# A change to a kernel

A Trainium2 kernel in raw Bass. Each change is traced through the code before it is run; then its result is given, and at the end why.

## The inputs

From the reference program:

~~~python
kernel_name = 'mk_conv_attn_hybrid_d2_conv_nchw128_r4_519542'
~~~

The reference program's inputs, by name, type and shape:

~~~text
x: float32 [8, 32, 16, 16]
L0_conv_offset_w: float32 [18, 32, 3, 3]
L0_conv_offset_b: float32 [18]
L0_conv_weight: float32 [32, 32, 3, 3]
L0_conv_bias: float32 [32]
L1_attn_W_in: float32 [32, 128]
L1_attn_W_delta: float32 [64, 64]
L1_attn_W_B: float32 [64, 64]
L1_attn_W_C: float32 [64, 64]
L1_attn_W_out: float32 [64, 32]
L1_attn_A: float32 [64, 64]
L1_attn_D: float32 [64]
L1_ffn_ffn_w1: float32 [33, 19, 32, 128]
L1_ffn_ffn_b1: float32 [33, 19, 128]
L1_ffn_ffn_w2: float32 [33, 19, 128, 32]
L1_ffn_ffn_b2: float32 [33, 19, 32]
L1_ffn_wq: float32 [33, 19, 32, 32]
L1_ffn_wk: float32 [33, 19, 32, 32]
L1_ffn_wv: float32 [33, 19, 32, 32]
L1_ffn_wo: float32 [33, 19, 32, 32]
L1_ffn_attn_mask: bool [33, 19]
L1_ffn_ffn_mask: bool [33, 19]
~~~

## The kernel

This version passes the check below. Parts that the changes do not touch are left out, as marked.

~~~python
from contextlib import ExitStack
import concourse.bass as bass
from concourse import mybir
B, C, HW = 8, 32, 256
SIDE = 16
PAIRS, HALVES = 4, 2
TAPS = 9
OFFS = 2 * TAPS
DI = 64
LAYERS, OPS, HID = 33, 19, 128
TOK = HALVES * HW
SEQ = PAIRS * HW
GN_EPS = 1e-5
BANK = 512
GROUPS, PER = 4, 16
def columns(sizes):
    at, out = 0, {}
    for name, size in sizes:
        out[name] = (at, at + size)
        at += size
    return out, at
CONST, CONST_W = columns([("offset_b", 1), ("conv_b", 1), ("level", SIDE), ("ident", 128),
                          ("centre", 128), ("pairs", PAIRS), ("onehot", HALVES * (2 * PER - 1)), ("grid", TOK)])
SSM, SSM_W = columns([("w_xs", PAIRS * DI), ("w_delta", 128), ("w_b", 128), ("w_c", 128),
                      ("w_gate", PAIRS * HALVES * 128), ("w_out", HALVES * C), ("a", DI)])
def hybrid_kernel(nc, x, const, offset_w, conv_w, ssm_w, spread_w, masks, steps, w_attn, w_up, w_down, out):
    f32, bf16, i32, u32, u8 = (mybir.dt.float32, mybir.dt.bfloat16, mybir.dt.int32, mybir.dt.uint32, mybir.dt.uint8)
    ALU = mybir.AluOpType
    ACT = mybir.ActivationFunctionType
    AX = mybir.AxisListType
    SCALE = 1.0 / C ** 0.5
    ctx = ExitStack()
    with ctx:
        def sb(name, shape, dt=f32):
            return ctx.enter_context(nc.sbuf_tensor(name, shape, dt))
        def sem(name):
            return ctx.enter_context(nc.semaphore(name))
# ... lines 38 to 51 left out
        t2 = sb("t2", [128, TOK])
# ... lines 53 to 59 left out
        fin = sb("fin", [128, TOK])
# ... lines 61 to 69 left out
        def region(phase, n):
            a = used[phase]
            used[phase] = a + n
            assert used[phase] <= 31 * 1024
            return pool[:, a:a + n]
        PADDED = SIDE + 2
        HATS = 8 * 6 * SIDE
# ... lines 77 to 95 left out
        wat = region("ffn", 128)
        wup = region("ffn", HID + 4)[:, 0:HID + 1]
        wdn = region("ffn", C + 4)[:, 0:C + 1]
# ... lines 99 to 105 left out
        hid = region("ffn", PAIRS * TOK).rearrange("p (q n) -> p q n", q=PAIRS)
# ... lines 107 to 111 left out
        tab = sb("tab", [1, OPS * 3 * LAYERS])
        cand = sb("cand", [1, 3 * LAYERS])
        best = sb("best", [1, 4])
        cur = sb("cur", [1, 1])
        ctl = sb("ctl", [1, 4], i32)
        first_hid = sb("first_hid", [128, 1])
        ps = ctx.enter_context(nc.psum_tensor("ps", [128, 8 * BANK], f32))
        def bank(i, n=1):
            return ps[:, i * BANK:(i + n) * BANK]
        SLOTS = 3
        def on_pool(e):
            return e % GROUPS == GROUPS - 1 and e < DI - 1
        def on_dve_upto(e):
            return sum(not on_pool(i) for i in range(e + 1))
        def slot(e):
            return bank(2 + 2 * ((e + 2) % SLOTS), 2)
# ... lines 128 to 153 left out
        eps_set = sem("eps_set")
        late_scanned, late_prod_ready = sem("late_scanned"), sem("late_prod_ready")
        h_ready, row_done, ctl_step, ctl_words, ctl_ready, ctl_read, held = map(
            sem, ["h_ready", "row_done", "ctl_step", "ctl_words", "ctl_ready", "ctl_read", "held"])
        w_attn_in, w_up_in, w_down_in = sem("w_attn_in"), sem("w_up_in"), sem("w_down_in")
        bd_ready, qkv_done, qv_ready, k_ready, score_done, max_ready, exp_done, probT_done, probT_ready = map(
            sem, ["bd_ready", "qkv_done", "qv_ready", "k_ready", "score_done", "max_ready", "exp_done", "probT_done",
                  "probT_ready"])
        pv_done, ri_wide_ready, ri_turn_done, ri_turned_ready, head_ready, attn_out, attn_step = map(
            sem, ["pv_done", "ri_wide_ready", "ri_turn_done", "ri_turned_ready", "head_ready", "attn_out", "attn_step"])
        relu_table, exp_table = sem("relu_table"), sem("exp_table")
        up_done, act_relu, down_done, step_over = map(sem, ["up_done", "act_relu", "down_done", "step_over"])
        first_up_done, first_relu = sem("first_up_done"), sem("first_relu")
        fin_ready = [sem(f"fin_ready{half}") for half in range(HALVES)]
        out_stored = sem("out_stored")
        block = ctx.enter_context(nc.Block())
        ROWS = 3
        def sampling_chunk(eng, it, j):
            eng.wait_ge(hat_ready, it + 1)
            if it:
                eng.wait_ge(samp_turned, 6 * (it - 1) + 2 * j + 2)
            now = hat[:, it, :, 2 * j:2 * j + 2, :]
            eng.tensor_tensor(samp[j].rearrange("p c (y x) -> p c y x", y=SIDE),
                              now[:, :, 0, :].unsqueeze(3).broadcast_to([128, 8, SIDE, SIDE]),
                              now[:, :, 1, :].unsqueeze(2).broadcast_to([128, 8, SIDE, SIDE]),
                              ALU.mult).then_inc(samp_made[j], 1)
        def column_half(c):
            return slice(c * BANK, (c + 1) * BANK)
        def turn_bank(q):
            return 4 if q == PAIRS - 1 else 2
        def hold(eng, semaphore, value):
            eng.wait_ge(semaphore, value)
            eng.sem_inc(held, 1)
        def load_control(eng, regs):
            eng.load(regs, ctl[0:1, 0:4])
            eng.sem_inc(ctl_read, 1)
        def store(eng, half):
            eng.dma_start(out[half], fin[:, half * HW:(half + 1) * HW]).then_inc(out_stored, 16)
        def control_registers(eng, tag):
            return [eng.alloc_register(f"{tag}_{n}") for n in ("layer", "op", "attn", "ffn")]
        def counters(eng, tag):
            regs = [eng.alloc_register(f"{tag}_{n}") for n in ("steps", "attns", "ffns")]
            for r in regs:
                eng.reg_mov(r, 0)
            return regs
        @block.sync
        def _(sp):
            for half in range(HALVES):
                sp.dma_start(xq[:, half * HW:(half + 1) * HW], x[half]).then_inc(x_in, 16)
            sp.dma_start(offw[:, :], offset_w).then_inc(offw_in, 16)
            sp.dma_start(cst[:, :], const).then_inc(const_in, 16)
            sp.dma_start(convw[:, :], conv_w).then_inc(convw_in, 16)
            sp.dma_start(ssmw[:, :], ssm_w).then_inc(ssmw_in, 16)
            sp.dma_start(spread[:, :], spread_w).then_inc(spread_in, 16)
            sp.dma_start(mask8[:, :], masks).then_inc(ctl_in, 16)
            sp.dma_start(stepno[:, :], steps).then_inc(ctl_in, 16)
            for p, groups in ((0, (0, 1)), (1, (0, 1)), (2, (0, 1)), (0, (2,)), (1, (2,)), (2, (2,)),
                              (0, (3,)), (1, (3,)), (2, (3,))):
                sp.wait_ge(part_ready[p], 2)
                for g in groups:
                    sp.dma_start(stack[32 * p:32 * p + 32, g * SEQ:(g + 1) * SEQ],
                                 pieces[p][32 * g:32 * g + 32, :]).then_inc(stack_in[g], 16)
            regs = control_registers(sp, "sp")
            steps_done, _, _ = counters(sp, "sp")
            layer, op = regs[0], regs[1]
            sp.wait_ge(ctl_ready, 1)
            load_control(sp, regs)
            with sp.While(lambda: sp.snap(layer) < LAYERS):
                with sp.If(sp.snap(steps_done) > 0):
                    hold(sp, step_over, sp.snap(steps_done))
                sp.reg_add(steps_done, steps_done, 1)
                at = sp.snap(sp.snap(layer) * OPS + sp.snap(op), min_val=0, max_val=LAYERS * OPS - 1)
                sp.dma_start(wup, w_up[bass.ds(at, 1), :, :].rearrange("o c n -> (o c) n").unsqueeze(0)
                             .broadcast_to([PAIRS, C, HID + 1])).then_inc(w_up_in, 16)
                sp.dma_start(wdn, w_down[bass.ds(at, 1), :, :].rearrange("o c n -> (o c) n")).then_inc(w_down_in, 16)
                hold(sp, w_up_in, sp.snap(steps_done) * 16)
                hold(sp, w_down_in, sp.snap(steps_done) * 16)
                hold(sp, ctl_ready, sp.snap(steps_done) + 1)
                load_control(sp, regs)
            sp.wait_ge(fin_ready[0], 1)
            store(sp, 0)
            sp.wait_ge(out_stored, 16 * HALVES)
        @block.gpsimd
        def _(pool_e):
            pool_e.memset(ones[:, :], 1.0).then_inc(table_input, 1)
            pool_e.memset(eps[:, :], GN_EPS).then_inc(eps_set, 1)
            pool_e.memset(zero_bf[:, :], 0.0).then_inc(zero_set, 1)
            pool_e.memset(xpad, 0.0).then_inc(pad_zeroed, 1)
            pool_e.memset(wbd[:, :, :], 0.0).then_inc(wbd_zeroed, 1)
            pool_e.wait_ge(spread_in, 16)
            pool_e.tensor_copy(picks[:, :].rearrange("p (j b d) -> p b j d", j=PER, b=HALVES),
                               spread[:, :].rearrange("p (b j) -> p b j", b=HALVES).unsqueeze(3)
                               .broadcast_to([96, HALVES, PER, DI])).then_inc(picks_ready, 1)
            pool_e.wait_ge(const_in, 16)
            onehot = part["onehot"].rearrange("p (b w) -> p b w", b=HALVES)
            pool_e.tensor_copy(chosen[:, 0:2 * PER - 1], onehot[:, 0, :]).then_inc(chosen_ready, 1)
            pool_e.tensor_copy(chosen[:, 2 * PER - 1:], onehot[:, 1, PER - 1:]).then_inc(chosen_ready, 1)
            pool_e.tensor_copy(row0_picks[:, :].rearrange("p (k d) -> p k d", k=GROUPS * HALVES),
                               ident.rearrange("p (k j) -> p k j", j=PER)[:, :, 0].unsqueeze(2)
                               .broadcast_to([128, GROUPS * HALVES, DI])).then_inc(row0_picks_ready, 1)
            for it in range(HALVES * ROWS):
                sampling_chunk(pool_e, it, 2)
            pool_e.wait_ge(c_ready, 1)
            def product(e):
                j, g = divmod(e, GROUPS)
                if j >= 2:
                    pool_e.wait_ge(prod_summed, j - 1)
                pool_e.wait_ge(scanned, e + 1)
                return prod[GROUPS * (j % 2) + g], state[e % GROUPS]
            def added(j):
                e = GROUPS * j + GROUPS - 1
                pool_e.wait_ge(delta_copied, j + 1)
                if j:
                    pool_e.wait_ge(scanned, e - GROUPS + 1)
                pool_e.tensor_tensor(dbx[e % GROUPS], bx, delta_wide[j % 2], ALU.mult).then_inc(pool_dbx_ready, 1)
            pool_e.wait_ge(bx_ready, 1)
            for e in range(DI - 2):
                j, g = divmod(e, GROUPS)
                to, of = product(e)
                pool_e.tensor_tensor(to, of, cn, ALU.mult).then_inc(prod_ready, 1)
                if g == 0 and j < PER - 1:
                    added(j)
            to, of = product(DI - 2)
            for c in range(2):
                pool_e.tensor_tensor(to[:, column_half(c)], of[:, column_half(c)], cn[:, column_half(c)],
                                     ALU.mult).then_inc(late_prod_ready, 1)
        @block.scalar
        def _(act):
            def bring_in(function, n):
                act.activation(unused[:, 0:1], ones[:, :], function).then_inc(act_step, 1)
                act.wait_ge(act_step, n)
# ... lines 285 to 287 left out
            act.wait_ge(gn_var, 2)
            act.activation(gsd[:, :], mv[:, :, 1], ACT.Sqrt, bias=eps[:, :]).then_inc(gn_sd, 1)
            def evacuate_filters(n):
                half, side = divmod(n, 2)
                for two in range(2):
                    act.wait_ge(z_done, 2 * n + two + 1)
                    act.activation(zs[:, half, 2 * two:2 * two + 2, side, :], bank(3 + 2 * two, 2)
                                   .rearrange("p (q k) -> p q k", q=2)[:, :, 0:TAPS * C], ACT.Copy).then_inc(z_ready, 1)
            def hats(i):
                act.wait_ge(hat_abs, i + 1)
                v = hat[:, i, :, :, :].rearrange("p c o y -> p (c o y)")
                act.activation(v, v, ACT.Relu, bias=1.0, scale=-1.0).then_inc(hat_ready, 1)
            evacuate_filters(0)
            evacuate_filters(1)
# ... lines 302 to 316 left out
            def layer_norm(n):
                act.wait_ge(ln_cen, n + 1)
                act.activation(sq[:, :], bank(1), ACT.Square).then_inc(ln_sq, 1)
                act.wait_ge(ln_var, n + 1)
                act.activation(root[:, :], bank(2)[:, 0:16], ACT.Sqrt, bias=eps[:, :]).then_inc(ln_sd, 1)
            layer_norm(0)
            act.wait_ge(xs_done, 1)
# ... lines 324 to 334 left out
            def copy_delta(e):
                j = e // GROUPS
                act.wait_ge(delta_spread, e + 1)
                if j >= 2:
                    act.wait_ge(pool_dbx_ready, j - 1)
                act.activation(delta_wide[j % 2], slot(e), ACT.Copy).then_inc(delta_copied, 1)
            for e in range(DI):
# ... lines 342 to 345 left out
                if on_pool(e):
                    act.wait_ge(delta_copied, j + 1)
                else:
                    act.wait_ge(dbx_ready, on_dve_upto(e))
                act.activation(decay[:, :, 1:HW], decay[:, :, 1:HW], ACT.Exp,
                               scale=wt["a"][:, PER * g + j:PER * g + j + 1]).then_inc(da_ready, 1)
                act.activation(decay[:, :, 0], zero_bf[:, 0:PAIRS], ACT.Copy).then_inc(da_ready, 1)
            act.wait_ge(gate_in_done, 1)
            act.activation(gate, slot(DI - 3), ACT.Silu).then_inc(gate_ready, 1)
            bring_in(ACT.Sqrt, 3)
            layer_norm(1)
            regs = control_registers(act, "act")
            steps_done, attns, ffns = counters(act, "act")
            act.wait_ge(ctl_ready, 1)
            load_control(act, regs)
            with act.While(lambda: act.snap(regs[0]) < LAYERS):
                act.reg_add(steps_done, steps_done, 1)
                with act.If(act.snap(regs[2]) > 0):
                    a = act.snap(attns)
                    at = act.snap(act.snap(regs[0]) * OPS + act.snap(regs[1]), min_val=0, max_val=LAYERS * OPS - 1)
                    act.dma_start(wat, w_attn[bass.ds(at, 1), :, :].rearrange("o c n -> (o c) n").unsqueeze(0)
                                  .broadcast_to([PAIRS, C, 128])).then_inc(w_attn_in, 16)
                    act.activation(unused[:, 1:2], ones[:, :], ACT.Exp).then_inc(exp_table, 1)
                    act.wait_ge(exp_table, a + 1)
                    act.wait_ge(qkv_done, 3 * a + 1)
                    act.activation(qs, bank(0), ACT.Copy).then_inc(qv_ready, 1)
                    act.wait_ge(qkv_done, 3 * a + 3)
                    act.activation(vs, bank(2), ACT.Copy).then_inc(qv_ready, 1)
                    for q in range(PAIRS):
                        act.wait_ge(max_ready, PAIRS * a + q + 1)
                        if q >= 2:
                            act.wait_ge(probT_done, PAIRS * a + q - 1)
                        for c in range(4):
                            i = 4 * q + c
                            act.activation(es[q % 2][:, c, :], bank(4 + 2 * (q % 2), 2)[:, c * HW:(c + 1) * HW],
                                           ACT.Exp, bias=nm[:, i:i + 1], scale=SCALE,
                                           accum_out=sm[:, i:i + 1]).then_inc(exp_done, 1)
                    act.wait_ge(ri_turn_done, a + 1)
                    act.activation(ri_turned, bank(1), ACT.Copy).then_inc(ri_turned_ready, 1)
                    act.reg_add(attns, attns, 1)
                with act.If(act.snap(regs[3]) > 0):
                    f = act.snap(ffns)
                    act.activation(unused[:, 2:3], ones[:, :], ACT.Relu).then_inc(relu_table, 1)
                    act.wait_ge(relu_table, f + 1)
                    act.wait_ge(w_down_in, act.snap(steps_done) * 16)
                    for q in range(PAIRS):
                        act.wait_ge(up_done, PAIRS * f + q + 1)
                        act.activation(hid[:, q, :], bank(4 + q), ACT.Relu, bias=wdn[:, C:C + 1]).then_inc(act_relu, 1)
                    act.wait_ge(down_done, f + 1)
                    act.activation(h[:, :], bank(0), ACT.Identity, bias=wup[:, HID:HID + 1]).then_inc(h_ready, 1)
                    act.reg_add(ffns, ffns, 1)
                hold(act, h_ready, 1 + act.snap(attns) + act.snap(ffns))
                act.sem_inc(step_over, 1)
                hold(act, ctl_ready, act.snap(steps_done) + 1)
                load_control(act, regs)
            act.wait_ge(fin_ready[1], 1)
            store(act, 1)
        @block.vector
        def _(dve):
            made = [0]
            def step(ins):
                ins.then_inc(dve_step, 1)
                made[0] += 1
            def settle():
                dve.wait_ge(dve_step, made[0])
            dve.wait_ge(x_in, 16 * HALVES)
            for half in range(HALVES):
                step(dve.bn_stats(stats[:, half, :], xq[:, half * HW:(half + 1) * HW]))
# ... lines 414 to 430 left out
            dve.wait_ge(const_in, 16)
            dve.scalar_tensor_tensor(off, bank(2), part["offset_b"], part["grid"], ALU.add, ALU.add)\
               .then_inc(off_ready, 1)
            def distances(i):
                kk, half = divmod(i, HALVES)
                pos = bank(1)[:, half * HW:(half + 1) * HW].rearrange("p (c o) -> p c o", c=8)[:, :, 6 * kk:6 * kk + 6]
                v = hat[:, i, :, :, :]
                dve.tensor_tensor(v, pos.unsqueeze(3).broadcast_to([128, 8, 6, SIDE]),
                                  part["level"].unsqueeze(1).unsqueeze(1).broadcast_to([128, 8, 6, SIDE]),
                                  ALU.subtract).then_inc(hat_diff, 1)
                dve.wait_ge(hat_diff, i + 1)
                flat = v.rearrange("p c o y -> p (c o y)")
                dve.scalar_tensor_tensor(flat, flat, -1.0, flat, ALU.mult, ALU.max).then_inc(hat_abs, 1)
            dve.wait_ge(offT_done, 1)
            for half in range(HALVES):
# ... lines 446 to 451 left out
            dve.wait_ge(conv_done, 1)
            dve.tensor_scalar(t1[:, :], bank(0), part["conv_b"], None, ALU.add).then_inc(ln_in, 1)
            def layer_norm(n, dst):
                dve.wait_ge(ln_sq, n + 1)
                step(dve.tensor_copy(cen[:, :], bank(1)))
                dve.wait_ge(ln_sd, n + 1)
                step(dve.reciprocal(inv[:, :], root[:, :]))
                settle()
                dve.tensor_copy(inv_wide[:, :].rearrange("p (k c) -> p k c", k=16),
                                inv[:, :].unsqueeze(2).broadcast_to([128, 16, C])).then_inc(ln_inv, 1)
                dve.wait_ge(ln_turned, n + 1)
                return dve.tensor_tensor(dst[:, :], cen[:, :], bank(2), ALU.mult)
# ... lines 464 to 486 left out
            def added(e):
                dve.wait_ge(delta_spread, e + 1)
                if e >= GROUPS:
                    dve.wait_ge(scanned, e - GROUPS + 1)
                dve.tensor_tensor(dbx[e % GROUPS], bx, slot(e), ALU.mult).then_inc(dbx_ready, 1)
            def scan(e):
                if on_pool(e):
                    dve.wait_ge(pool_dbx_ready, e // GROUPS + 1)
                else:
                    dve.wait_ge(dbx_ready, on_dve_upto(e))
                dve.wait_ge(da_ready, 2 * e + 2)
                if e >= GROUPS:
                    dve.wait_ge(prod_ready, e - GROUPS + 1)
                dve.tensor_tensor_scan(state[e % GROUPS], slot(e), dbx[e % GROUPS], 0.0, ALU.mult, ALU.add)\
                   .then_inc(scanned, 1)
            added(0)
# ... lines 503 to 509 left out
            for c in range(2):
                dve.tensor_tensor_scan(state[-1][:, column_half(c)], slot(DI - 1)[:, column_half(c)],
                                       dbx[-1][:, column_half(c)], 0.0, ALU.mult, ALU.add).then_inc(late_scanned, 1)
                dve.wait_ge(late_scanned, c + 1)
                dve.wait_ge(prod_summed, PER - 2)
# ... lines 515 to 522 left out
            for half in range(HALVES):
                ins = dve.tensor_tensor(t2[:, half * HW:(half + 1) * HW], t1[:, half * HW:(half + 1) * HW],
                                        bank(2)[:, half * HW:(half + 1) * HW], ALU.add)
                if half:
                    ins.then_inc(ln_in, 1)
                else:
                    step(ins)
            settle()
            layer_norm(1, h).then_inc(h_ready, 1)
            regs = control_registers(dve, "dve")
            steps_done, attns, ffns = counters(dve, "dve")
            op_reg = dve.alloc_register("dve_chosen")
            def next_step(n):
                hold(dve, row_done, n + 1)
                c = 6 * n
                row = bank(3)[0:1, 0:OPS]
                dve.max(top[:, :], row).then_inc(ctl_step, 1)
                hold(dve, ctl_step, c + 1)
                dve.max_index(idx[:, :], top[:, :], row).then_inc(ctl_step, 1)
                hold(dve, ctl_step, c + 2)
                dve.load([op_reg], idx[0:1, 0:1])
                op = dve.snap(op_reg, min_val=0, max_val=OPS - 1)
                v = cand[:, :].rearrange("p (s l) -> p s l", s=3)
                dve.scalar_tensor_tensor(v, stepno[:, 0:LAYERS].unsqueeze(1).broadcast_to([1, 3, LAYERS]), cur[:, 0:1],
                                         tab[:, bass.ds(op * (3 * LAYERS), 3 * LAYERS)]
                                         .rearrange("p (s l) -> p s l", s=3), ALU.is_gt, ALU.mult).then_inc(ctl_step, 1)
                dve.wait_ge(ctl_step, c + 3)
                dve.tensor_reduce(best[:, 0:3], v, AX.X, ALU.max).then_inc(ctl_step, 1)
                dve.wait_ge(ctl_step, c + 4)
                dve.tensor_scalar(cur[:, :], best[:, 0:1], -1.0, float(LAYERS), ALU.mult, ALU.add).then_inc(ctl_step, 1)
                dve.wait_ge(ctl_read, 3 * n + 1)
                dve.tensor_scalar(ctl[:, 2:4], best[:, 1:3], best[:, 0:1], None, ALU.is_equal).then_inc(ctl_step, 1)
            def publish(n):
                dve.tensor_copy(ctl[:, 1:2], idx[:, 0:1]).then_inc(ctl_words, 1)
                dve.wait_ge(ctl_step, 6 * n + 5)
                dve.tensor_copy(ctl[:, 0:1], cur[:, :]).then_inc(ctl_words, 1)
                dve.wait_ge(ctl_words, 2 * n + 2)
                dve.wait_ge(ctl_step, 6 * n + 6)
                dve.sem_inc(ctl_ready, 1)
                dve.load(regs, ctl[0:1, 0:4])
            dve.sem_inc(ctl_read, 1)
            next_step(0)
            publish(0)
            with dve.While(lambda: dve.snap(regs[0]) < LAYERS):
                dve.reg_add(steps_done, steps_done, 1)
                with dve.If(dve.snap(regs[2]) > 0):
                    a = dve.snap(attns)
                    dve.wait_ge(w_attn_in, 16 * a + 16)
                    dve.wait_ge(wbd_zeroed, 1)
                    for q in range(PAIRS):
                        s = slice(C * q, C * q + C)
                        dve.tensor_copy(wbd[s, :, s], wat[s, :].rearrange("p (w n) -> p w n", w=4))\
                           .then_inc(bd_ready, 1)
                    dve.wait_ge(qkv_done, 3 * a + 2)
                    dve.tensor_copy(ks, bank(1)).then_inc(k_ready, 1)
                    chain = [0]
                    def attention_step(ins):
                        ins.then_inc(attn_step, 1)
                        chain[0] += 1
                        dve.wait_ge(attn_step, 5 * a + chain[0])
                    def maxima(q):
                        dve.wait_ge(score_done, PAIRS * a + q + 1)
                        m = slice(4 * q, 4 * q + 4)
                        attention_step(dve.tensor_reduce(mx[:, m], bank(4 + 2 * (q % 2), 2)
                                                         .rearrange("p (c k) -> p c k", c=4), AX.X, ALU.max))
                        dve.tensor_scalar(nm[:, m], mx[:, m], -SCALE, None, ALU.mult).then_inc(max_ready, 1)
                    def turned(q):
                        dve.wait_ge(probT_done, PAIRS * a + q + 1)
                        dve.tensor_copy(pt[q % 2], bank(turn_bank(q), 2)).then_inc(probT_ready, 1)
# ... lines 592 to 599 left out
                    dve.tensor_copy(ri_wide.rearrange("p (c q d) -> p c q d", c=4, q=PAIRS),
                                    ri.rearrange("p (q c) -> p c q", q=PAIRS).unsqueeze(3)
                                    .broadcast_to([128, 4, PAIRS, C])).then_inc(ri_wide_ready, 1)
                    turned(PAIRS - 1)
                    dve.wait_ge(ri_turned_ready, a + 1)
                    dve.wait_ge(pv_done, a + 1)
                    dve.tensor_tensor(ot, bank(0), ri_turned, ALU.mult).then_inc(head_ready, 1)
                    dve.wait_ge(attn_out, a + 1)
                    dve.tensor_copy(h[:, :], bank(1)).then_inc(h_ready, 1)
                    dve.reg_add(attns, attns, 1)
                with dve.If(dve.snap(regs[3]) > 0):
                    f = dve.snap(ffns)
                    dve.wait_ge(w_down_in, dve.snap(steps_done) * 16)
                    dve.wait_ge(first_up_done, f + 1)
                    dve.tensor_scalar(first_hid[:, :], bank(1)[:, 0:1], wdn[:, C:C + 1], 0.0, ALU.add, ALU.max)\
                       .then_inc(first_relu, 1)
                    dve.reg_add(ffns, ffns, 1)
                k = dve.snap(steps_done)
                next_step(k)
                publish(k)
            hold(dve, h_ready, 1 + dve.snap(attns) + dve.snap(ffns))
            for half in range(HALVES):
                cols = slice(half * HW, (half + 1) * HW)
                dve.tensor_tensor(fin[:, cols], t2[:, cols], h[:, cols], ALU.add).then_inc(fin_ready[half], 1)
        @block.tensor
        def _(pe):
            def quad(q):
                return slice(C * q, C * q + C)
            def offset_taps(taps):
                for t in taps:
                    dy, dx = divmod(t, 3)
                    ins = pe.matmul(bank(2), offw[:, t * 128:(t + 1) * 128], xpad[:, :, dy:dy + SIDE, dx:dx + SIDE],
                                    start=t == 0, stop=t == TAPS - 1)
                return ins
            def filters(n):
                half, side = divmod(n, 2)
                for q in range(PAIRS):
                    if n > 1 and q == 0:
                        keep_warm(4)
                    if n and q % 2 == 0:
                        pe.wait_ge(z_ready, 2 * n - 1 + q // 2)
                    px = xn[quad(q), half * HW + side * 128:half * HW + side * 128 + 128]
                    ins = pe.matmul(bank(3 + q)[:, 0:TAPS * C], px, convw[quad(q), :], start=True, stop=True)
                    if q % 2:
                        ins.then_inc(z_done, 1)
            def keep_warm(n, at=7):
                for _ in range(n):
                    pe.matmul(bank(at), zero_bf[:, 0:128], zero_bf[:, :], start=True, stop=True)
            pe.wait_ge(zero_set, 1)
            keep_warm(12)
# ... lines 650 to 662 left out
            pe.wait_ge(x_in, 16 * HALVES)
            pe.matmul(bank(0), ident, xq[:, :], start=True, stop=False)
            pe.wait_ge(z_ready, 8)
            def turn(it, j):
                pe.wait_ge(samp_made[j], it + 1)
                for side in range(2):
# ... lines 669 to 671 left out
                    for q in range(2):
                        for hh in range(2):
                            for t in range(2):
                                at = q * BANK + hh * HW + t * 128
                                ins = pe.transpose(bank(2 + 2 * (s % 3), 2)[:, at:at + 128],
                                                   samp[j][:, 4 * t + 2 * side + q, hh * 128:hh * 128 + 128], ident)
                    ins.then_inc(samp_turned, 1)
            def tap_sum(it, j):
                kk, half = divmod(it, HALVES)
                k = 3 * kk + j
                pe.wait_ge(turned_ready, 6 * it + 2 * j + 2)
                for hh in range(2):
                    for q in range(PAIRS):
                        ins = pe.matmul(bank(0)[quad(q), half * HW:(half + 1) * HW],
                                        zs[:, half, q, hh, k * C:(k + 1) * C],
                                        sampT[j][:, q, hh, :], start=False, stop=False)
                ins.then_inc(chunk_summed, 1)
# ... lines 689 to 693 left out
            tap_sum(*chunks[-1])
            pe.matmul(bank(0), zero_bf[:, 0:128], zero_bf[:, :], start=False, stop=True).then_inc(conv_done, 1)
            def layer_norm(n, src):
                pe.wait_ge(ln_in, n + 1)
                pe.matmul(bank(1), part["centre"], src[:, :], start=True, stop=True).then_inc(ln_cen, 1)
                keep_warm(4)
                pe.wait_ge(ln_sq, n + 1)
# ... lines 701 to 709 left out
            layer_norm(0, t1)
            def project(at, weights, inc):
                for c in range(2):
                    pe.matmul(bank(at + c), weights, xs[:, column_half(c)], start=True, stop=True).then_inc(inc, 1)
            pe.wait_ge(ssmw_in, 16)
            pe.wait_ge(ln_out, 1)
# ... lines 716 to 721 left out
            def gate_input(q):
                for half in range(HALVES):
                    at = (HALVES * q + half) * 128
                    ins = pe.matmul(slot(DI - 3)[:, q * HW:(q + 1) * HW], wt["w_gate"][:, at:at + 128],
                                    tn[:, half * HW:(half + 1) * HW], start=half == 0, stop=half == 1)
                return ins
# ... lines 728 to 733 left out
            def spread_row0(g):
                for p in range(3):
                    for c in range(2):
                        if g == 0:
                            pe.wait_ge(part_ready[p], c + 1)
                        ins = pe.matmul(slot(g)[:, column_half(c)], row0_picks[:, g * 128:(g + 1) * 128],
                                        pieces[p][:, column_half(c)], start=p == 0, stop=p == 2)
                ins.then_inc(delta_spread, 1)
            def spread_delta(e):
# ... lines 743 to 754 left out
                for c in range(2):
                    ins = pe.matmul(slot(e)[:, column_half(c)], picks[:, j * 128:(j + 1) * 128],
                                    stack[0:96, g * SEQ + c * BANK:g * SEQ + (c + 1) * BANK], start=True, stop=True)
                ins.then_inc(delta_spread, 1)
            def add_products(j, c):
                for g in range(GROUPS):
                    ins = pe.matmul(bank(c)[quad(g), :], chosen[:, PER - 1 - j:3 * PER - 1 - j],
                                    prod[GROUPS * (j % 2) + g][:, column_half(c)], start=False, stop=j == PER - 1)
                return ins
            for e in range(DI):
                spread_delta(e)
                j, g = divmod(e, GROUPS)
                if e == 2:
                    pe.wait_ge(bx_ready, 1)
                    for c in range(2):
                        pe.matmul(bank(c), zero_bf[:, 0:128], zero_bf[:, :], start=True, stop=False)
                    pe.wait_ge(chosen_ready, 2)
                if j and g == 3:
# ... lines 773 to 786 left out
            for q in range(PAIRS):
                pe.wait_ge(gated_ready, q // 2 + 1)
                for half in range(HALVES):
                    ins = pe.matmul(bank(2)[quad(q), half * HW:(half + 1) * HW],
                                    wt["w_out"][:, half * C:(half + 1) * C],
                                    gated[:, q * HW:(q + 1) * HW], start=True, stop=True)
            ins.then_inc(mix_done, 1)
            layer_norm(1, t2)
            regs = control_registers(pe, "pe")
            steps_done, attns, ffns = counters(pe, "pe")
            def first_token(n):
                pe.wait_ge(h_ready, n)
                pe.matmul(bank(3)[0:1, 0:32], h[:, 0:1], ident[:, 0:C], start=True, stop=True).then_inc(row_done, 1)
            first_token(1)
            keep_warm(14)
            pe.wait_ge(ctl_ready, 1)
            load_control(pe, regs)
            with pe.While(lambda: pe.snap(regs[0]) < LAYERS):
                pe.reg_add(steps_done, steps_done, 1)
                keep_warm(10)
                with pe.If(pe.snap(regs[2]) > 0):
                    a = pe.snap(attns)
                    keep_warm(9)
                    pe.wait_ge(bd_ready, PAIRS * a + PAIRS)
                    pe.wait_ge(h_ready, 1 + a + pe.snap(ffns))
                    for w in range(2):
                        pe.matmul(bank(w), wbd[:, w, :], h[:, :], start=True, stop=True).then_inc(qkv_done, 1)
                    for c in range(4):
                        ins = pe.matmul(bank(2)[:, c * 128:(c + 1) * 128], h[:, c * 128:(c + 1) * 128], wbd[:, 2, :],
                                        start=True, stop=True)
                    ins.then_inc(qkv_done, 1)
                    pe.wait_ge(qv_ready, 2 * a + 1)
                    pe.wait_ge(k_ready, a + 1)
                    def scores(q):
                        if q >= 2:
                            pe.wait_ge(exp_done, 16 * a + 4 * q - 4)
                        for half in range(HALVES):
                            for t in range(2):
                                c0 = half * HW + t * 128
                                ins = pe.matmul(bank(4 + 2 * (q % 2) + half)[:, t * HW:(t + 1) * HW],
                                                qs[quad(q), c0:c0 + 128], ks[quad(q), half * HW:(half + 1) * HW],
                                                start=True, stop=True)
                        ins.then_inc(score_done, 1)
                    def turn_probabilities(q):
                        pe.wait_ge(exp_done, 16 * a + 4 * q + 4)
                        if 0 < q < PAIRS - 1:
                            pe.wait_ge(probT_ready, PAIRS * a + q)
                        for half in range(HALVES):
                            for kt in range(2):
                                for t in range(2):
                                    at = ((half * 2 + kt) * 2 + t) * 128
                                    ins = pe.transpose(bank(turn_bank(q), 2)[:, at:at + 128],
                                                       es[q % 2][:, 2 * half + t, kt * 128:kt * 128 + 128], ident)
                        ins.then_inc(probT_done, 1)
                    def values_times_probabilities(q0):
                        pe.wait_ge(probT_ready, PAIRS * a + q0 + 2)
                        for half in range(HALVES):
                            for kt in range(2):
                                for q in (q0, q0 + 1):
                                    v0 = (2 * half + kt) * 128 + C * q
                                    ins = pe.matmul(bank(0)[quad(q), half * HW:(half + 1) * HW], vs[:, v0:v0 + C],
                                                    pt[q % 2][:, (2 * half + kt) * HW:(2 * half + kt + 1) * HW],
                                                    start=kt == 0, stop=kt == 1)
                        return ins
# ... lines 851 to 859 left out
                    turn_probabilities(3)
                    pe.wait_ge(ri_wide_ready, a + 1)
                    for c in range(4):
                        ins = pe.transpose(bank(1)[:, c * 128:(c + 1) * 128], ri_wide[:, c * 128:(c + 1) * 128], ident)
                    ins.then_inc(ri_turn_done, 1)
                    values_times_probabilities(2).then_inc(pv_done, 1)
                    keep_warm(4)
                    pe.wait_ge(head_ready, a + 1)
                    pe.matmul(bank(1), wbd[:, 3, :], ot, start=True, stop=True).then_inc(attn_out, 1)
                    keep_warm(4)
                    pe.reg_add(attns, attns, 1)
                with pe.If(pe.snap(regs[3]) > 0):
                    f = pe.snap(ffns)
                    pe.wait_ge(w_up_in, pe.snap(steps_done) * 16)
                    pe.wait_ge(h_ready, 1 + pe.snap(attns) + f)
                    pe.matmul(bank(1)[:, 0:1], wup[quad(0), 0:HID], h[quad(0), 0:1], start=True, stop=True)\
                      .then_inc(first_up_done, 1)
                    for q in range(PAIRS):
                        pe.matmul(bank(4 + q), wup[quad(q), 0:HID], h[quad(q), :], start=True, stop=True)\
                          .then_inc(up_done, 1)
                    pe.wait_ge(w_down_in, pe.snap(steps_done) * 16)
                    pe.wait_ge(first_relu, f + 1)
                    pe.matmul(bank(3)[0:1, 0:C], first_hid[:, :], wdn[:, 0:C], start=True, stop=False)
                    pe.matmul(bank(3)[0:1, 0:C], wup[quad(0), HID:HID + 1], ident[quad(0), 0:C], start=False, stop=True)\
                      .then_inc(row_done, 1)
                    for q in range(PAIRS):
                        pe.wait_ge(act_relu, PAIRS * f + q + 1)
                        ins = pe.matmul(bank(0)[quad(q), :], wdn[:, 0:C], hid[:, q, :], start=True, stop=True)
                    ins.then_inc(down_done, 1)
                    pe.reg_add(ffns, ffns, 1)
                with pe.If(pe.snap(regs[3]) < 1):
                    first_token(1 + pe.snap(attns) + pe.snap(ffns))
                keep_warm(6)
                hold(pe, ctl_ready, pe.snap(steps_done) + 1)
                load_control(pe, regs)
def _constants(np):
    level = np.arange(SIDE, dtype=np.float32)
    grid = np.zeros((PAIRS, C, HALVES, SIDE, SIDE), np.float32)
    for k in range(TAPS):
        kh, kw = divmod(k, 3)
# ... lines 900 to 905 left out
    for half in range(HALVES):
        onehot[half, :, half, PER - 1] = 1.0
    return {"pairs": pairs, "onehot": onehot.reshape(128, -1), "level": np.tile(level, (128, 1)),
            "ident": np.eye(128, dtype=np.float32), "centre": centre,
            "grid": grid.reshape(128, TOK)}
def _packed(np, where, width, parts):
    out = np.zeros((128, width), np.float32)
    for name, (a, b) in where.items():
        out[:, a:b] = parts[name]
    return out
def kernel(**inputs):
# ... lines 917 to 921 left out
    def quad_rows(a):
        return np.tile(a, (PAIRS, 1))
    def block_diagonal(a, n):
        out = np.zeros((n, a.shape[0], n, a.shape[1]), a.dtype)
        for i in range(n):
            out[i, :, i] = a
        return out.reshape(n * a.shape[0], n * a.shape[1])
    def group_columns(a):
        bd = block_diagonal(a, HALVES).reshape(128, HALVES, GROUPS, PER)
        return bd.transpose(0, 2, 1, 3).reshape(128, 128)
# ... lines 932 to 941 left out
    for half in range(HALVES):
# ... lines 943 to 945 left out
    for half in range(HALVES):
        w_gate[:, half, :, half] = w_in[:, DI:].reshape(C, GROUPS, PER)
    ssm = {"w_xs": block_diagonal(w_in[:, :DI], PAIRS), "w_delta": group_columns(g["L1_attn_W_delta"]),
           "w_b": block_diagonal(g["L1_attn_W_B"], HALVES), "w_c": block_diagonal(g["L1_attn_W_C"], HALVES),
           "w_gate": block_diagonal(w_gate.reshape(C, -1), PAIRS),
           "w_out": w_out.reshape(128, HALVES * C), "a": np.tile(g["L1_attn_A"].T, (HALVES, 1))}
# ... lines 952 to 954 left out
    w_attn = np.concatenate([g[f"L1_ffn_{w}"].reshape(n, C, C) for w in ("wq", "wk", "wv", "wo")], axis=2)
    w_up = np.concatenate([g["L1_ffn_ffn_w1"].reshape(n, C, HID), g["L1_ffn_ffn_b2"].reshape(n, C, 1)], axis=2)
    w_down = np.concatenate([g["L1_ffn_ffn_w2"].reshape(n, HID, C), g["L1_ffn_ffn_b1"].reshape(n, HID, 1)], axis=2)
    arrays = {
# ... lines 959 to 962 left out
        "spread_dram": np.tile(np.eye(32, dtype=np.float32), (3, 1)).astype(ml_dtypes.bfloat16),
# ... lines 964 to 968 left out
    aps = [nc.dram_tensor(k, a.shape, mybir.dt.from_np(a.dtype), kind="ExternalInput").ap() for k, a in arrays.items()]
    out = nc.dram_tensor("out_dram", (B, C, HW), mybir.dt.float32, kind="ExternalOutput").ap()
# ... lines 971 to 975 left out
~~~

## The check

Each version is built for the chip and then run in the instruction-level simulator with its race detector on. The run must end, and the outputs must be finite and agree with the reference within bounds. A version can fail by a data race, a semaphore race, a deadlock, NaN or inf, wrong values, a read of memory that it has not written, or a refusal by the build. The simulator fills memory that was never written with NaN and refuses most reads of bytes that still belong to an earlier tile.

## Change 1, to the kernel above

~~~diff
--- before.py
+++ after.py
@@ -163,7 +163,7 @@
             sem, ["pv_done", "ri_wide_ready", "ri_turn_done", "ri_turned_ready", "head_ready", "attn_out", "attn_step"])
         relu_table, exp_table = sem("relu_table"), sem("exp_table")
         up_done, act_relu, down_done, step_over = map(sem, ["up_done", "act_relu", "down_done", "step_over"])
-        first_up_done, first_relu = sem("first_up_done"), sem("first_relu")
+        first_up_done, first_relu, dve_relu = sem("first_up_done"), sem("first_relu"), sem("dve_relu")
         fin_ready = [sem(f"fin_ready{half}") for half in range(HALVES)]
         out_stored = sem("out_stored")
         block = ctx.enter_context(nc.Block())
@@ -214,15 +214,22 @@
                     sp.dma_start(stack[32 * p:32 * p + 32, g * SEQ:(g + 1) * SEQ],
                                  pieces[p][32 * g:32 * g + 32, :]).then_inc(stack_in[g], 16)
             regs = control_registers(sp, "sp")
-            steps_done, _, _ = counters(sp, "sp")
+            steps_done, attns, _ = counters(sp, "sp")
             layer, op = regs[0], regs[1]
             sp.wait_ge(ctl_ready, 1)
             load_control(sp, regs)
             with sp.While(lambda: sp.snap(layer) < LAYERS):
+                at = sp.snap(sp.snap(layer) * OPS + sp.snap(op), min_val=0, max_val=LAYERS * OPS - 1)
+                with sp.If(sp.snap(regs[2]) > 0):
+                    with sp.If(sp.snap(attns) > 0):
+                        hold(sp, bd_ready, sp.snap(attns) * PAIRS)
+                    sp.dma_start(wat, w_attn[bass.ds(at, 1), :, :].rearrange("o c n -> (o c) n").unsqueeze(0)
+                                 .broadcast_to([PAIRS, C, 128])).then_inc(w_attn_in, 16)
+                    sp.reg_add(attns, attns, 1)
                 with sp.If(sp.snap(steps_done) > 0):
                     hold(sp, step_over, sp.snap(steps_done))
+                    hold(sp, fin_ready[1], sp.snap(steps_done) + 1)
                 sp.reg_add(steps_done, steps_done, 1)
-                at = sp.snap(sp.snap(layer) * OPS + sp.snap(op), min_val=0, max_val=LAYERS * OPS - 1)
                 sp.dma_start(wup, w_up[bass.ds(at, 1), :, :].rearrange("o c n -> (o c) n").unsqueeze(0)
                              .broadcast_to([PAIRS, C, HID + 1])).then_inc(w_up_in, 16)
                 sp.dma_start(wdn, w_down[bass.ds(at, 1), :, :].rearrange("o c n -> (o c) n")).then_inc(w_down_in, 16)
@@ -230,7 +237,7 @@
                 hold(sp, w_down_in, sp.snap(steps_done) * 16)
                 hold(sp, ctl_ready, sp.snap(steps_done) + 1)
                 load_control(sp, regs)
-            sp.wait_ge(fin_ready[0], 1)
+            hold(sp, fin_ready[0], sp.snap(steps_done) + 1)
             store(sp, 0)
             sp.wait_ge(out_stored, 16 * HALVES)
         @block.gpsimd
@@ -362,9 +369,6 @@
                 act.reg_add(steps_done, steps_done, 1)
                 with act.If(act.snap(regs[2]) > 0):
                     a = act.snap(attns)
-                    at = act.snap(act.snap(regs[0]) * OPS + act.snap(regs[1]), min_val=0, max_val=LAYERS * OPS - 1)
-                    act.dma_start(wat, w_attn[bass.ds(at, 1), :, :].rearrange("o c n -> (o c) n").unsqueeze(0)
-                                  .broadcast_to([PAIRS, C, 128])).then_inc(w_attn_in, 16)
                     act.activation(unused[:, 1:2], ones[:, :], ACT.Exp).then_inc(exp_table, 1)
                     act.wait_ge(exp_table, a + 1)
                     act.wait_ge(qkv_done, 3 * a + 1)
@@ -388,17 +392,18 @@
                     act.activation(unused[:, 2:3], ones[:, :], ACT.Relu).then_inc(relu_table, 1)
                     act.wait_ge(relu_table, f + 1)
                     act.wait_ge(w_down_in, act.snap(steps_done) * 16)
-                    for q in range(PAIRS):
+                    for q in range(1, PAIRS):
                         act.wait_ge(up_done, PAIRS * f + q + 1)
                         act.activation(hid[:, q, :], bank(4 + q), ACT.Relu, bias=wdn[:, C:C + 1]).then_inc(act_relu, 1)
                     act.wait_ge(down_done, f + 1)
+                    act.wait_ge(fin_ready[1], act.snap(steps_done))
                     act.activation(h[:, :], bank(0), ACT.Identity, bias=wup[:, HID:HID + 1]).then_inc(h_ready, 1)
                     act.reg_add(ffns, ffns, 1)
                 hold(act, h_ready, 1 + act.snap(attns) + act.snap(ffns))
                 act.sem_inc(step_over, 1)
                 hold(act, ctl_ready, act.snap(steps_done) + 1)
                 load_control(act, regs)
-            act.wait_ge(fin_ready[1], 1)
+            hold(act, fin_ready[1], act.snap(steps_done) + 1)
             store(act, 1)
         @block.vector
         def _(dve):
@@ -532,6 +537,7 @@
             regs = control_registers(dve, "dve")
             steps_done, attns, ffns = counters(dve, "dve")
             op_reg = dve.alloc_register("dve_chosen")
+            had_ffn = dve.alloc_register("dve_had_ffn")
             def next_step(n):
                 hold(dve, row_done, n + 1)
                 c = 6 * n
@@ -563,8 +569,15 @@
             dve.sem_inc(ctl_read, 1)
             next_step(0)
             publish(0)
+            def sums_with_residual():
+                for half in range(HALVES):
+                    cols = slice(half * HW, (half + 1) * HW)
+                    dve.tensor_tensor(fin[:, cols], t2[:, cols], h[:, cols], ALU.add).then_inc(fin_ready[half], 1)
+            dve.wait_ge(h_ready, 1)
+            sums_with_residual()
             with dve.While(lambda: dve.snap(regs[0]) < LAYERS):
                 dve.reg_add(steps_done, steps_done, 1)
+                dve.reg_mov(had_ffn, regs[3])
                 with dve.If(dve.snap(regs[2]) > 0):
                     a = dve.snap(attns)
                     dve.wait_ge(w_attn_in, 16 * a + 16)
@@ -613,14 +626,21 @@
                     dve.wait_ge(first_up_done, f + 1)
                     dve.tensor_scalar(first_hid[:, :], bank(1)[:, 0:1], wdn[:, C:C + 1], 0.0, ALU.add, ALU.max)\
                        .then_inc(first_relu, 1)
+                    dve.wait_ge(up_done, PAIRS * f + 1)
+                    dve.tensor_scalar(hid[:, 0, :], bank(4), wdn[:, C:C + 1], 0.0, ALU.add, ALU.max).then_inc(dve_relu, 1)
                     dve.reg_add(ffns, ffns, 1)
                 k = dve.snap(steps_done)
                 next_step(k)
                 publish(k)
-            hold(dve, h_ready, 1 + dve.snap(attns) + dve.snap(ffns))
-            for half in range(HALVES):
-                cols = slice(half * HW, (half + 1) * HW)
-                dve.tensor_tensor(fin[:, cols], t2[:, cols], h[:, cols], ALU.add).then_inc(fin_ready[half], 1)
+                with dve.If(dve.snap(had_ffn) > 0):
+                    dve.wait_ge(down_done, dve.snap(ffns))
+                    for half in range(HALVES):
+                        cols = slice(half * HW, (half + 1) * HW)
+                        dve.scalar_tensor_tensor(fin[:, cols], bank(0)[:, cols], wup[:, HID:HID + 1], t2[:, cols],
+                                                 ALU.add, ALU.add).then_inc(fin_ready[half], 1)
+                with dve.If(dve.snap(had_ffn) < 1):
+                    dve.wait_ge(h_ready, 1 + dve.snap(attns) + dve.snap(ffns))
+                    sums_with_residual()
         @block.tensor
         def _(pe):
             def quad(q):
@@ -809,6 +829,7 @@
                     keep_warm(9)
                     pe.wait_ge(bd_ready, PAIRS * a + PAIRS)
                     pe.wait_ge(h_ready, 1 + a + pe.snap(ffns))
+                    pe.wait_ge(fin_ready[1], pe.snap(steps_done))
                     for w in range(2):
                         pe.matmul(bank(w), wbd[:, w, :], h[:, :], start=True, stop=True).then_inc(qkv_done, 1)
                     for c in range(4):
@@ -874,16 +895,24 @@
                     pe.wait_ge(h_ready, 1 + pe.snap(attns) + f)
                     pe.matmul(bank(1)[:, 0:1], wup[quad(0), 0:HID], h[quad(0), 0:1], start=True, stop=True)\
                       .then_inc(first_up_done, 1)
-                    for q in range(PAIRS):
+                    def up(q):
                         pe.matmul(bank(4 + q), wup[quad(q), 0:HID], h[quad(q), :], start=True, stop=True)\
                           .then_inc(up_done, 1)
+                    up(0)
+                    up(1)
                     pe.wait_ge(w_down_in, pe.snap(steps_done) * 16)
                     pe.wait_ge(first_relu, f + 1)
                     pe.matmul(bank(3)[0:1, 0:C], first_hid[:, :], wdn[:, 0:C], start=True, stop=False)
                     pe.matmul(bank(3)[0:1, 0:C], wup[quad(0), HID:HID + 1], ident[quad(0), 0:C], start=False, stop=True)\
                       .then_inc(row_done, 1)
+                    up(2)
+                    up(3)
+                    pe.wait_ge(fin_ready[1], pe.snap(steps_done))
                     for q in range(PAIRS):
-                        pe.wait_ge(act_relu, PAIRS * f + q + 1)
+                        if q == 0:
+                            pe.wait_ge(dve_relu, f + 1)
+                        else:
+                            pe.wait_ge(act_relu, (PAIRS - 1) * f + q)
                         ins = pe.matmul(bank(0)[quad(q), :], wdn[:, 0:C], hid[:, q, :], start=True, stop=True)
                     ins.then_inc(down_done, 1)
                     pe.reg_add(ffns, ffns, 1)
~~~

### Trace

1. Hunks in order.
 - Semaphore `dve_relu` is added.
 - SP: counts `attns`, loads `wat` (w_attn_in) ahead of the `step_over` hold, holds `bd_ready`, adds a hold on `fin_ready[1]`, and computes `at` earlier. Its final wait becomes `steps_done + 1`.
 - ACT: loses the `wat` load, does relus q=1..3 (banks 5..7), and waits for `fin_ready[1]` before writing `h`. Its final wait changes.
 - DVE: register `had_ffn`; a first sum `fin = t2 + h`; relu of bank 4 into `hid[:, 0, :]`; after `publish`, `fin` from bank 0, `wup` and `t2`, or from `h`.
 - PE: `fin_ready[1]` waits before qkv and down; ups split 0,1 | row | 2,3; `act_relu` count 3 per ffn.

2. `wat`, first trip. SP waits `ctl_ready` 1, and attns=0 skips the hold. The DMA brings w_attn_in to 16, and DVE waits `16 * a + 16` = 16. Second load: SP holds bd_ready ≥ 4. Those four copies have read `wat` and come after w_attn_in 16, so two loads never share the semaphore in flight. Load k holds 4k, and DVE cannot raise bd_ready further without that load. Closed by `hold(sp, bd_ready, sp.snap(attns) * PAIRS)`.

3. Does the early load hit pool bytes of an older phase? The first load follows `ctl_ready` 1, which DVE raises after row_done 1, which PE raises after h_ready. The old ACT load followed the same wait. `wup`, the next region of the same phase, is also loaded by SP behind it. Later loads run beside the previous step, but `wat` has its own columns in phase "ffn". The remaining regions are partly unprinted, and nothing printed makes them overlap.

4. Count of `fin_ready[1]`: the first sum gives 1, and step n ends with n+1. SP at the start of step n has steps_done = n-1 and holds n, so the `wup` read of step n-1 has ended before the overwrite. At n=1 the hold is skipped and nobody has read `wup`. PE and ACT have steps_done = n and wait for n, which is the sum of step n-1. The end waits ask for N+1, which the last sum gives. The same engine makes half 0 before half 1.

5. Writes to `h`. In an ffn step ACT waits `down_done` f+1 and fin_ready n, so an earlier DVE sum of `h` has finished. In an attention step DVE writes `h` itself, after waiting for `attn_out`, which PE raises behind its `fin_ready[1]` wait, so its own earlier sum has finished. PE reads `h` in the ups, all issued before down; the Trainium skill's TensorE page states that MATMULs start and complete in program order, so down_done covers them. `h_ready` has two incrementing engines: the next DVE increment needs attn_out, and PE reached that after h_ready 1 + a + ffns, which includes the ACT increment.

6. `hid[:, 0, :]`: DVE waits up_done ≥ 4f+1, so bank 4 is full. The earlier reader was the down matmul of the previous ffn, ordered by the DVE wait on `down_done`. PE waits dve_relu f+1 for q=0. For q=1,2,3 it waits 3f+1, 3f+2, 3f+3; at f=0 that is 1,2,3 and at f=5 it is 16,17,18, matching three ACT relus per ffn. ACT waits 4f+2..4f+4 for its banks. `keep_warm` writes bank 7 after act_relu 3f+3 was waited for.

7. Is there a cycle? In an ffn step PE issues first_up, up 0 and up 1, then waits first_relu. DVE needs only first_up_done and w_down_in. DVE then needs up_done 4f+1, already issued. PE gives row_done, then up 2 and 3, then needs fin_ready n, which DVE made before entering step n. DVE publishes and waits down_done; PE gets there through dve_relu and act_relu. ACT needs down_done and fin_ready n. No cycle. With attention alone, the else branch waits for an `h_ready` that DVE has already raised.

8. Registers: `publish` reloads `regs`, but `had_ffn` was moved before it. `ffns` is already f+1 when `down_done` is waited for. On SP, `at` is taken after `load_control` and before its uses.

9. Operands and values: `scalar_tensor_tensor` has one PSUM tensor (bank 0), a [128,1] SBUF scalar and `t2`. This is the same form as the offset instruction, within the limit of one PSUM tensor input. The sum (bank 0 + b2) + t2 equals t2 + h. The DVE relu, add then max with 0, equals ACT's Relu with bias. `wup` has landed, since down_done follows PE's w_up_in wait.

10. Bank 0 against writers: PE writes it next in qkv or down. Both sit behind fin_ready[1] for DVE, and behind h_ready for ACT. Closed.

11. Bank 0 between its two readers: is ACT's `act.activation(h[:, :], bank(0), ACT.Identity, ...)` ordered with DVE's `dve.scalar_tensor_tensor(fin[:, cols], bank(0)[:, cols], ...)`? In step n ACT waits down_done f+1 and fin_ready ≥ n, which is the previous sum. DVE waits down_done, with ffns = f+1, hence the same increment. The DVE waits in between are row_done, ctl_step, ctl_read 3n+1 and ctl_words. `ctl_read` shows only that ACT loaded its control words for step n, before this activation. DVE does not wait for h_ready in this branch. Nothing orders the pair either way.

12. Can they overlap? Row_done comes before ups 2 and 3 and the four down matmuls, so DVE's short control chain can be over when down_done rises. Both engines can then start on all four quadrants of bank 0. The Trainium skill's PSUM page says that two engines on one bank and quadrant collide even when both only read, and colliding reads mostly return wrong data. The printed `layer_norm` fits that rule: DVE's copy of `bank(1)` waits for `ln_sq`, raised by ACT's read of that bank, although its data is ready at ln_cen. The relus use separate banks: 4 on DVE, 5..7 on ACT.

13. Weighing: counts, buffers and values close. The remaining fault is the unordered pair of reads of bank 0 in every ffn step, from the first one on. Whether the detector treats two reads as a bank conflict is not fixed by printed lines, which leaves real room for a pass. The expectation is a PSUM bank conflict between ACT's write of `h` from bank 0 and DVE's new sum from bank 0.

Verdict before the run: it fails with a data race (chance of passing: 42 in 100).

### Result

The version failed with a data race.

~~~text
PsumBankConflict: PSUM bank conflict (core 0): Activation READ(ps) and the earlier DVE READ(ps) both use PSUM bank 0, partitions 0-31, and nothing orders them: the earlier instruction is DVE instruction #193 and engine Activation is only synchronized with DVE instructions through #183.
Prior Instruction I-1698 : DVE TensorScalarPtr out=[dt.float32@fin_set+256:[[512, 128], [1, 256]]] in=[dt.float32@ps_set+256:[[4096, 128], [1, 256]], dt.float32@pool_set+256:[[31744, 128], [1, 1]], dt.float32@t2_set+256:[[512, 128], [1, 256]]] op0=AluOpType.add reverse0=False op1=AluOpType.add reverse1=False apply_transpose=False is_tensor_scalar_addr=False is_scalar_tensor_tensor=True is_tensor_tensor_scan=False negate_second_output=False  update:S[fin_ready1]++1
Current Instruction I-929 : ACT Activation wait:S[fin_ready1]>=R[Activation_Activation_act_steps_snap_926] out=[dt.float32@h_set:[[512, 128], [1, 512]]] in=[dt.float32@ps_set:[[4096, 128], [1, 512]], dt.float32@pool_set+256:[[31744, 128], [1, 1]], 1, 0] func=ActivationFunctionType.Identity  update:S[h_ready]++1
~~~

## Trying a fix

Steps 11 and 12 found this fault. Prior I-1698 is DVE's half-1 sum into `fin`; current I-929 is ACT's Identity into `h`. Both read bank 0, partitions 0-31, and ACT's knowledge of DVE ends at #183, before #193.

~~~diff
--- before.py
+++ after.py
@@ -635,4 +635,5 @@
                 with dve.If(dve.snap(had_ffn) > 0):
                     dve.wait_ge(down_done, dve.snap(ffns))
+                    dve.wait_ge(h_ready, 1 + dve.snap(attns) + dve.snap(ffns))
                     for half in range(HALVES):
                         cols = slice(half * HW, (half + 1) * HW)
~~~

DVE now reads bank 0 only after ACT's activation has raised `h_ready`; both registers already include this step, so the count is exact. ACT needs only `down_done` and `fin_ready[1]` at n, which DVE raised one step earlier, so no cycle forms. Later increments of `h_ready` follow the counted ones. The remaining risk is a second fault hidden by the first, in the early `wat` load or the new control flow; the printed orders speak for a pass. Chance of passing: 87 in 100.

The patched version passed the check.

The run confirms that DVE's wait on `h_ready` orders both of its bank 0 reads behind ACT's; no chip ran the patched version. It cures the fault. It puts DVE's sum behind ACT's activation, as the old final sum stood behind `h_ready`, and leaves the `down_done` wait implied. ACT could instead wait for the current sum, untried. "ACT needs only `down_done` and `fin_ready[1]`" is false: `relu_table`, `w_down_in` and `up_done` are waited for too. None of them depends on DVE's sum of the current step, so still no cycle forms.

## Why change 1 failed

The deciding rule is that two engines' reads of one PSUM bank and quadrant also need an order. It stands in the checker's message and on the Trainium skill's PSUM page. Before the change ACT alone read this result from bank 0, and DVE took `h` behind its `h_ready` hold.

A chip is exposed too: the page reports a collision error and mostly wrong data for overlapping ScalarE and VectorE reads. This kernel on a chip was not run.

The trace in hindsight. The forecast was right, and step 11 decided it. Step 12 applied the read-against-read rule and found the same habit in `layer_norm`.

The result settles the doubt of step 13, "Whether the detector treats two reads as a bank conflict": it does. Recounted, the waits 3f+1 to 3f+3 at f=5 are 16, 17, 18, and the `fin_ready[1]` counts of step 4 hold. Step 3 rested partly on left-out region lines. The trace named no second fault, and the patched version showed none.

To carry over. When a change gives a second engine an access to a PSUM bank, check that a wait orders it with every other engine's access to the same bank and quadrant, reads against reads and different columns included; a shared wait on the producer's semaphore does not order two readers against each other.
